# A change to a kernel

A Trainium2 kernel in Tile for eight cores. Each change is traced through the code before it is run; then its result is given, and at the end why.

## The inputs

From the reference program:

~~~python
kernel_name = 'mk_vit_tower_postln_d1_tok_img768_r4_ac5911'
~~~

The reference program's inputs, by name, type and shape, before any split over the cores:

~~~text
x: bfloat16 [32, 64, 64, 3]
L0_tok_W: bfloat16 [768, 192]
L0_tok_b: bfloat16 [192]
L0_tok_pos_emb: bfloat16 [16, 192]
L0_attn_Wq: bfloat16 [192, 192]
L0_attn_bq: bfloat16 [192]
L0_attn_Wk: bfloat16 [192, 192]
L0_attn_bk: bfloat16 [192]
L0_attn_Wv: bfloat16 [192, 192]
L0_attn_bv: bfloat16 [192]
L0_attn_Wout: bfloat16 [192, 192]
L0_attn_bout: bfloat16 [192]
L0_ffn_W1: bfloat16 [8, 192, 768]
L0_ffn_b1: bfloat16 [8, 768]
L0_ffn_W2: bfloat16 [8, 768, 192]
L0_ffn_b2: bfloat16 [8, 192]
L0_ffn_Wr: bfloat16 [192, 8]
L0_ffn_br: bfloat16 [8]
~~~

## The kernel

This version passes the check below.

~~~python
import numpy as np
import concourse.bass as bass
from concourse import mybir
BF = mybir.dt.bfloat16
F32 = mybir.dt.float32
AF = mybir.ActivationFunctionType
ALU = mybir.AluOpType
AX = mybir.AxisListType
ALLC = ("core_a", "core_b", "hbm")
GROUPS = [list(range(8))]
BANK = 2048
def input_shard_spec():
    return {
        "x": (None, ("core_a", "core_b"), "hbm", None),
        "L0_tok_pos_emb": (ALLC, None),
        "L0_ffn_W1": (ALLC, None, None),
        "L0_ffn_b1": (ALLC, None),
        "L0_ffn_W2": (ALLC, None, None),
    }
WARM = [18, 0, 9, 12, 0, 0, 3]
def _consts():
    c = np.zeros((128, 18), np.float32)
    p = np.arange(128)
    c[:, 0] = (p // 16) % 2 == 0
    c[:, 1] = (p // 16) % 2 == 1
    c[:, 2:18] = (p[:, None] % 16) == np.arange(16)[None, :]
    return c
def _bf16(v):
    bits = np.array([v], np.float32).view(np.uint32) & np.uint32(0xFFFF0000)
    return float(bits.view(np.float32)[0])
def kernel(tc, ins, outs):
    nc = tc.nc
    ET = mybir.EngineType
    consts = nc.inline_tensor(_consts(), name="consts")
    with tc.sbuf_pool(name="sb", bufs=1) as sb, tc.psum_pool(name="ps", bufs=1) as ps:
        with tc.manual_schedule(engines={ET.PE, ET.Activation, ET.DVE, ET.Pool}):
            _emit(tc, nc, ins, outs, consts, sb, ps)
def _emit(tc, nc, ins, outs, consts, sb, ps):
    def S(name, shape, dt=BF):
        return sb.tile(shape, dt, name=name)
    def P(name, shape, bank, dt=F32):
        return ps.tile(shape, dt, name=name, offset=bank * BANK)
    cst = S("cst", [128, 18], F32)
    ident = S("ident", [128, 128])
    X = S("X", [128, 4, 2, 48])
    Wtok = S("Wtok", [99, 4, 2, 192])
    xT = S("xT", [99, 2, 4, 64])
    Wnat = [S(f"Wnat{i}", [96, 2, 193 if i == 3 else 192]) for i in range(4)]
    WT = [S(f"WT{i}", [97, 2, 192]) for i in range(4)]
    Wr = S("Wr", [128, 2, 8])
    brr = S("brr", [64, 8])
    W1a = S("W1a", [128, 768])
    W1b = S("W1b", [128, 768])
    b1p = S("b1p", [128, 768])
    ones = S("ones", [128, 512])
    W2 = S("W2", [128, 6, 192])
    b2r = S("b2r", [128, 192])
    names = ["L0_attn_Wk", "L0_attn_Wq", "L0_attn_Wv", "L0_attn_Wout"]
    bnames = ["L0_attn_bk", "L0_attn_bq", "L0_attn_bv", "L0_attn_bout"]
    def ldW(i):
        nc.sync.dma_start(out=Wnat[i][:, :, 0:192], in_=ins[names[i]].rearrange("(t p) e -> p t e", p=96))
    nc.sync.dma_start(out=X[:].rearrange("p r w c -> p (r w c)"), in_=ins["x"].rearrange("i (g r) w c -> (i g) (r w c)", g=4))
    ldW(1)
    Wtd = ins["L0_tok_W"].rearrange("(g p r) e -> p g (r e)", g=4, r=2)
    for g in (0, 2):
        nc.sync.dma_start(out=Wtok[0:96, g : g + 2].rearrange("p g r e -> p g (r e)"), in_=Wtd[:, g : g + 2])
    ldW(0)
    ldW(2)
    nc.sync.dma_start(out=cst[:], in_=consts[:, :])
    nc.sync.dma_start(out=WT[0][96:97, 1, :], in_=ins[bnames[0]][:].unsqueeze(0))
    ldW(3)
    W1d = ins["L0_ffn_W1"][0]
    nc.sync.dma_start(out=W1a[:], in_=W1d[0:128, :])
    nc.sync.dma_start(out=W1b[0:64, :], in_=W1d[128:192, :])
    nc.sync.dma_start(out=W1b[64:128, :], in_=W1d[128:192, :])
    nc.sync.dma_start(out=W2[:], in_=ins["L0_ffn_W2"][0].rearrange("(p k) d -> p k d", k=6))
    C3 = S("C3", [96, 2, 192])
    nc.vector.memset(ident[:], 0.0)
    nc.vector.memset(xT[96:99, 1, 3, :], 1.0)
    nc.gpsimd.dma_start(out=Wtok[96:98, 3, 1, :], in_=ins["L0_tok_pos_emb"][:, :])
    nc.gpsimd.dma_start(out=Wtok[98:99, 3, 1, :], in_=ins["L0_tok_b"][:].unsqueeze(0))
    nc.gpsimd.affine_select(
        out=ident[:], in_=ident[:], compare_op=ALU.not_equal, fill=1.0, base=0, pattern=[[-1, 128]], channel_multiplier=1
    )
    nc.gpsimd.tensor_copy(
        xT[96:98, 1, 3, :].rearrange("p (w i) -> p w i", w=2), ident[96:98, 96:98].unsqueeze(2).to_broadcast([2, 2, 32])
    )
    for i in (1, 2):
        nc.gpsimd.dma_start(out=WT[i][96:97, 1, :], in_=ins[bnames[i]][:].unsqueeze(0))
    hT = S("hT", [97, 2, 64])
    attnT = S("attnT", [97, 2, 64])
    hsA = S("hsA", [128, 64])
    hsB = S("hsB", [128, 64])
    everyA = [S(f"everyA{h}", [128, 8, 32]) for h in range(2)]
    everyB = S("everyB", [128, 8, 64])
    Vx = S("Vx", [128, 6, 4, 17])
    Wx = S("Wx", [128, 480])
    econst = S("econst", [64, 8], F32)
    junk = S("junk", [128, 128])
    nc.vector.memset(junk[:], 0.0)
    dps = [P(f"dp{b}", [128, 128], b) for b in (3, 1, 0, 5)]
    def warm(n, w=0, cols=128):
        for _ in range(n):
            nc.tensor.matmul(dps[w][0:cols], junk[:, 0:cols], junk[:], start=True, stop=True)
    nc.vector.memset(hT[96:97, 1, :], 1.0)
    nc.vector.memset(attnT[96:97, 1, :], 1.0)
    nc.vector.memset(Vx[:], 0.0)
    for g in range(4):
        nc.vector.memset(Vx[32 * g : 32 * g + 32, :, g, 16], 1.0)
    nc.vector.memset(ones[:], 1.0)
    A = S("A", [128, 8, 16])
    nc.vector.memset(A[64:128], 0.0)
    nc.vector.memset(C3[:], -1.0 / 64)
    nc.gpsimd.affine_select(
        out=C3[:], in_=C3[:], compare_op=ALU.not_equal, fill=191.0 / 64, base=0, pattern=[[96, 2], [-1, 192]], channel_multiplier=1
    )
    nc.gpsimd.dma_start(
        out=Wnat[3][:, :, 192:193], in_=ins[bnames[3]].rearrange("(t p o) -> p t o", t=2, o=1), allow_slow_non_contiguous=True
    )
    nc.gpsimd.dma_start(out=b2r[:], in_=ins["L0_ffn_b2"][:, :].unsqueeze(1).to_broadcast([8, 16, 192]))
    maskS = cst[0:96, 0:2]
    maskD = cst[0:64, 2:18]
    nc.scalar.preload_act_table_set("exp_and_friends")
    nc.scalar.copy(b1p[:].rearrange("p (a b) -> p a b", a=6), junk[:].unsqueeze(1).to_broadcast([128, 6, 128]))
    nc.sync.dma_start(out=b1p[0:1, :], in_=ins["L0_ffn_b1"][:, :])
    nc.sync.dma_start(out=Wr[:, 0, :], in_=ins["L0_ffn_Wr"][0:128, :])
    nc.sync.dma_start(out=Wr[0:64, 1, :], in_=ins["L0_ffn_Wr"][128:192, :])
    nc.sync.dma_start(out=brr[:], in_=ins["L0_ffn_br"][:].unsqueeze(0).to_broadcast([64, 8]))
    warm(WARM[0])
    X2 = [S(f"X2{w}", [128, 192]) for w in range(2)]
    xps = [P(f"xps{r}", [96, 2, 128], r, BF) for r in range(2)]
    for w in range(2):
        nc.vector.tensor_copy(X2[w][:].rearrange("p (r c) -> p r c", r=4), X[:, :, w, :])
    for r in range(2):
        for w in range(2):
            for c in range(0, 96, 32):
                nc.tensor.transpose(xps[r][c : c + 32, w, :], X2[w][:, r + 2 * c : r + 2 * c + 63 : 2], ident[:])
    for g in (0, 2):
        for r in range(2):
            src = xps[r][:].rearrange("p w (i g) -> p g w i", g=4)[:, g : g + 2]
            dst = xT[0:96, r, g : g + 2].rearrange("p g (w i) -> p g w i", w=2)
            if r == 1:
                nc.scalar.copy(dst, src)
            else:
                nc.vector.tensor_copy(dst, src)
    epsc = S("epsc", [128, 2])
    nc.vector.memset(epsc[:], 0.0)
    for col, left in enumerate((np.sqrt(192 * 9e-5), np.sqrt(192 * 1e-5))):
        for row in (0, 32, 64):
            part = _bf16(left)
            nc.vector.memset(epsc[row : row + 1, col : col + 1], part)
            left -= part
    nc.vector.memset(Wx[:], 0.0)
    nc.vector.memset(econst[:], float(np.e))
    def wtrans(i, tiles, blocks=((0, 0), (0, 1), (1, 0), (1, 1))):
        for ti, to in blocks:
                for c in range(0, 96, 32):
                    nc.tensor.transpose(
                        tiles[ti][c : c + 32, to * 96 : to * 96 + 96],
                        Wnat[i][:, to, ti * 96 + c : ti * 96 + c + 32],
                        ident[0:96, 0:96],
                    )
    def kk(t):
        return 96 + t
    wq = P("wq", [96, 2, 192], 6, BF)
    wk = [P(f"wk{i}", [96, 192], 5 + i, BF) for i in range(2)]
    wv = P("wv", [96, 2, 192], 3, BF)
    wo = P("wo", [97, 2, 192], 4)
    wtrans(1, [wq[:, 0], wq[:, 1]])
    nc.scalar.copy(WT[1][0:96], wq[:])
    warm(WARM[1])
    hps = [P("hps0", [96, 64], 2), P("hps1", [96, 64], 7)]
    order = [(g, r) for gg in (0, 2) for r in (0, 1) for g in (gg, gg + 1)]
    def emb(t, i):
        g, r = order[i]
        n = 99 if i == 7 else 96
        for c in range(0, 96, 32):
            nc.tensor.matmul(
                hps[t][c : c + 32, :],
                Wtok[0:n, g, r, t * 96 + c : t * 96 + c + 32],
                xT[0:n, r, g, :],
                start=i == 0,
                stop=i == 7,
            )
    for i in (0, 2, 4):
        for t in range(2):
            emb(t, i)
            emb(t, i + 1)
    for i in (6, 7):
        for t in range(2):
            emb(t, i)
    nc.vector.tensor_copy(hT[0:96, 0, :], hps[0][:])
    nc.scalar.copy(hT[0:96, 1, :], hps[1][:])
    wtrans(0, wk)
    nc.scalar.copy(WT[0][0:96, 0], wk[0][:])
    nc.vector.tensor_copy(WT[0][0:96, 1], wk[1][:])
    kps = [P(f"kps{t}", [96, 64], (0, 2)[t]) for t in range(2)]
    qps = [P(f"qps{t}", [96, 64], (1, 4)[t]) for t in range(2)]
    qTm = [S(f"qTm{t}", [96, 2, 64]) for t in range(2)]
    kT = [S(f"kT{t}", [96, 64]) for t in range(2)]
    def proj(i, dst):
        for to in range(2):
            for t in range(2):
                for c in range(0, 96, 32):
                    nc.tensor.matmul(
                        dst[to][c : c + 32],
                        WT[i][0 : kk(t), t, to * 96 + c : to * 96 + c + 32],
                        hT[0 : kk(t), t, :],
                        start=t == 0,
                        stop=t == 1,
                    )
    proj(1, [qps[0][:], qps[1][:]])
    for t in range(2):
        nc.vector.tensor_tensor(
            out=qTm[t][:],
            in0=qps[t][:].unsqueeze(1).to_broadcast([96, 2, 64]),
            in1=maskS.unsqueeze(2).to_broadcast([96, 2, 64]),
            op=ALU.mult,
        )
    wtrans(2, [wv[:, 0], wv[:, 1]], ((0, 0),))
    proj(0, [kps[0][:], kps[1][:]])
    wtrans(2, [wv[:, 0], wv[:, 1]], ((0, 1), (1, 0), (1, 1)))
    for t in range(2):
        nc.scalar.copy(kT[t][:], kps[t][:])
    nc.vector.tensor_copy(WT[2][0:96], wv[:])
    def vproj():
        for hh in range(2):
            for t in range(2):
                nc.tensor.matmul(
                    vps[64 * hh : 64 * hh + 64, :],
                    hT[0 : kk(t), t, :],
                    WT[2][0 : kk(t), t, hh * 96 : hh * 96 + 96],
                    start=t == 0,
                    stop=t == 1,
                )
    vps = P("vps", [128, 96], 2)
    rps = P("rps", [64, 193], 3)
    sps = P("sps", [128, 3, 512], 5)
    for hh in range(2):
        for w in range(2):
            g = 2 * hh + w
            for j in range(3):
                for p in range(2):
                    nc.tensor.matmul(
                        sps[32 * g : 32 * g + 32, j, 32 * p : 32 * p + 32],
                        qTm[hh][32 * j : 32 * j + 32, p, 32 * w : 32 * w + 32],
                        kT[hh][32 * j : 32 * j + 32, 32 * w : 32 * w + 32],
                        start=True,
                        stop=True,
                    )
    vproj()
    for t in range(2):
        nc.tensor.matmul(rps[:, 0:192], hT[0:96, t, :], C3[:, t, :], start=t == 0, stop=False)
    nc.tensor.matmul(rps[:, 192:193], ones[:, 0:64], epsc[:, 0:1], start=False, stop=False)
    for ti in range(2):
        for to in range(2):
            nc.tensor.matmul(
                wo[:, ti, :], Wnat[3][:, to, ti * 96 : ti * 96 + 97], C3[:, to, :], start=to == 0, stop=to == 1
            )
    sview = sps[:, :, 0:64].rearrange("p j (s k) -> p s j k", s=2)
    smax = [S(f"smax{i}", [128, 3], F32) for i in range(2)]
    sd = [S(f"sd{i}", [128, 3, 32], F32) for i in range(2)]
    E = [S(f"E{i}", [128, 96]) for i in range(2)]
    PT = [S(f"PT{i}", [128, 96]) for i in range(2)]
    avp = [P(f"avp{i}", [96, 4, 17], i) for i in range(2)]
    rec = [S(f"rec{i}", [96, 4], F32) for i in range(2)]
    an = S("an", [96, 4, 2, 16])
    def vcopy(g):
        nc.scalar.copy(Vx[32 * g : 32 * g + 32, :, g, 0:16], vps[32 * g : 32 * g + 32, :].rearrange("p (h d) -> p h d", d=16))
    for i in range(2):
        nc.vector.tensor_reduce(out=smax[i][:], in_=sview[:, i], axis=AX.X, op=ALU.max)
    for i in range(2):
        nc.vector.tensor_tensor(
            out=sd[i][:], in0=sview[:, i], in1=smax[i][:].unsqueeze(2).to_broadcast([128, 3, 32]), op=ALU.subtract
        )
    for g in range(3):
        vcopy(g)
    for i in range(2):
        nc.scalar.activation(E[i][:], sd[i][:].rearrange("p j k -> p (j k)"), AF.Exp, scale=0.25)
    vcopy(3)
    nc.scalar.copy(WT[3][:], wo[:])
    nc.scalar.preload_act_table_set("sqrt_and_friends")
    warm(WARM[2], 1)
    for i in range(2):
        nc.vector.transpose(PT[i][:], E[i][:])
    for i in range(2):
        for j in range(3):
            nc.tensor.matmul(
                avp[i][32 * j : 32 * j + 32], PT[i][:, 32 * j : 32 * j + 32], Vx[:, 2 * j + i, :, :], start=True, stop=True
            )
    warm(WARM[3], 3)
    for i in range(2):
        nc.vector.reciprocal(rec[i][:], avp[i][:, :, 16])
    for i in range(2):
        nc.vector.tensor_tensor(
            out=an[:, :, i, :], in0=avp[i][:, :, 0:16], in1=rec[i][:].unsqueeze(2).to_broadcast([96, 4, 16]), op=ALU.mult
        )
    for t in range(2):
        nc.vector.transpose(attnT[0:96, t, :], an[:, 2 * t : 2 * t + 2].rearrange("p g s d -> p (g s d)"))
    for t in range(2):
        for c in (0, 32):
            nc.tensor.matmul(
                rps[c : c + 32, 0:192], attnT[0 : kk(t), t, c : c + 32], WT[3][0 : kk(t), t, :], start=False, stop=t == 1
            )
    fps = [P(f"fps{k}", [128, 512], (4, 5, 6, 7, 2, 3)[k]) for k in range(6)]
    b1v = b1p[:].rearrange("d (p k) -> d k p", k=6)
    def bias(k):
        nc.tensor.matmul(fps[k][:], b1v[:, k, :], ones[:], start=True, stop=False)
    for k in range(4):
        bias(k)
    warm(WARM[4], 3)
    def rstd_of(src, cent, nm):
        sq = S("sq" + nm, [64, 193])
        ss = S("ss" + nm, [64, 1], F32)
        std = S("std" + nm, [64, 1], F32)
        rstd = S("rstd" + nm, [64, 1], F32)
        nc.scalar.activation(sq[:], src, AF.Square, accum_out=ss[:])
        nc.scalar.activation(std[:], ss[:], AF.Sqrt, scale=1.0 / 192)
        nc.vector.tensor_copy(cent, src[:, 0:192])
        nc.vector.reciprocal(rstd[:], std[:])
        return rstd
    rc = S("rc", [64, 192])
    rstd = rstd_of(rps[:], rc[:], "a")
    dg = S("dg", [64, 64])
    nc.vector.tensor_scalar(out=dg[:], in0=ident[0:64, 0:64], scalar1=rstd[:], scalar2=None, op0=ALU.mult)
    tpA = P("tpA", [128, 64], 1)
    tpB = P("tpB", [128, 64], 0)
    nc.tensor.matmul(tpA[:], rc[:, 0:128], dg[:], start=True, stop=True)
    nc.tensor.matmul(tpB[0:64, :], rc[:, 128:192], dg[:], start=True, stop=True)
    nc.tensor.matmul(tpB[64:128, :], rc[:, 128:192], dg[:], start=True, stop=True)
    nc.scalar.copy(hsA[:], tpA[:])
    nc.vector.tensor_copy(hsB[:], tpB[:])
    nc.scalar.preload_act_table_set("gelu_apprx_tanh_and_others")
    with tc.collective(
        replica_groups=GROUPS, shared_outs=[everyA[0][:], everyA[1][:], everyB[:]], sems=3, stream="x"
    ) as cc:
        for i, (e, h) in enumerate(((everyA[0], hsA[:, 0:32]), (everyA[1], hsA[:, 32:64]), (everyB, hsB[:]))):
            inc = cc.remote_dma_broadcast_einops(e[:], h, remote_sem=cc.sems[i], repeat="R p f -> S p R f")
        for i, e in enumerate((everyA[0], everyA[1], everyB)):
            cc.wait_inc(cc.sems[i], inc, acquire=[e[:]])
    w2m = S("w2m", [128, 7], F32)
    W2c = S("W2c", [128, 6, 192])
    b2c = S("b2c", [128, 192])
    nc.vector.reduce_sum(w2m[:, 0:3], W2[:, 0:3], axis=AX.X)
    bias(4)
    bias(5)
    warm(WARM[5], 2)
    lps = P("lps", [64, 8], 1)
    nc.tensor.matmul(lps[:], hsA[:], Wr[:, 0, :], start=True, stop=False)
    nc.tensor.matmul(lps[:], hsB[0:64, :], Wr[0:64, 1, :], start=False, stop=True)
    warm(WARM[6], 2)
    lg = S("lg", [64, 8], F32)
    top = S("top", [64, 8], F32)
    ld = S("ld", [64, 8], F32)
    ee = S("ee", [64, 8], F32)
    esum = S("esum", [64, 1], F32)
    erec = S("erec", [64, 1], F32)
    gm = S("gm", [64, 8], F32)
    nc.vector.tensor_tensor(out=lg[:], in0=lps[:], in1=brr[:], op=ALU.add)
    nc.vector.max(top[:], lg[:])
    nc.vector.tensor_scalar(out=ld[:], in0=lg[:], scalar1=top[:, 0:1], scalar2=None, op0=ALU.subtract)
    nc.gpsimd.tensor_tensor(out=ee[:], in0=econst[:], in1=ld[:], op=ALU.pow)
    nc.vector.reduce_sum(w2m[:, 3:6], W2[:, 3:6], axis=AX.X)
    nc.vector.reduce_sum(w2m[:, 6:7], b2r[:], axis=AX.X)
    nc.vector.tensor_scalar(out=w2m[:], in0=w2m[:], scalar1=1.0 / 192, scalar2=None, op0=ALU.mult)
    for k in range(6):
        nc.vector.tensor_scalar(out=W2c[:, k, :], in0=W2[:, k, :], scalar1=w2m[:, k : k + 1], scalar2=None, op0=ALU.subtract)
    nc.vector.reduce_sum(esum[:], ee[:], axis=AX.X)
    nc.vector.reciprocal(erec[:], esum[:])
    nc.vector.scalar_tensor_tensor(out=gm[:], in0=lg[:], scalar=top[:, 1:2], in1=ee[:], op0=ALU.is_ge, op1=ALU.mult)
    nc.vector.scalar_tensor_tensor(
        out=A[0:64],
        in0=gm[:].unsqueeze(2).to_broadcast([64, 8, 16]),
        scalar=erec[:],
        in1=maskD.unsqueeze(1).to_broadcast([64, 8, 16]),
        op0=ALU.mult,
        op1=ALU.mult,
    )
    nc.vector.tensor_scalar(out=b2c[:], in0=b2r[:], scalar1=w2m[:, 6:7], scalar2=None, op0=ALU.subtract)
    Wf = S("Wf", [128, 64])
    dgp = S("dgp", [64, 64])
    nc.vector.tensor_copy(
        dgp[:].rearrange("p (h w a) -> p w h a", h=2, w=2), dg[:].rearrange("p (w h a) -> p w h a", w=2, h=2)
    )
    hid = S("hid", [128, 6, 512])
    pieces = ((0, 1), (2,), (3,))
    ysb = [S(f"ysb{i}", [128, len(p), 192]) for i, p in enumerate(pieces)]
    z = [S(f"z{i}", [128, len(p), 192]) for i, p in enumerate(pieces)]
    where = {m: (i, p.index(m)) for i, p in enumerate(pieces) for m in p}
    yps = [P(f"yps{m}", [128, 192], (0, 1, 4, 5)[m]) for m in range(4)]
    W1av = W1a[:].rearrange("d (p k) -> d k p", k=6)
    W1bv = W1b[:].rearrange("d (p k) -> d k p", k=6)
    def passA(k, h):
        nc.tensor.matmul(
            fps[k][:].rearrange("p (s w i) -> p s w i", s=8, w=2)[:, :, h, :], W1av[:, k, :], everyA[h][:], start=False, stop=k >= 2 and h == 1
        )
    def passB(pr):
        for i in range(2):
            h = slice(64 * i, 64 * i + 64)
            nc.tensor.matmul(fps[2 * pr + i][:], W1bv[h, 2 * pr + i, :], everyB[h], start=False, stop=pr == 0)
    def gelu(k):
        nc.scalar.activation(
            hid[:, k, :].rearrange("p (m s a) -> p s m a", m=4, s=8),
            fps[k][:].rearrange("p (s m a) -> p s m a", s=8, m=4),
            AF.Gelu_apprx_tanh,
        )
    def ffn2(k, ms=range(4)):
        for m in ms:
            nc.tensor.matmul(yps[m][:], hid[:, k, m * 128 : m * 128 + 128], W2c[:, k, :], start=k == 0, stop=k == 5)
    for h in range(2):
        for k in range(2):
            passA(k, h)
    passB(0)
    gelu(0)
    gelu(1)
    passB(1)
    passB(2)
    for k in (2, 3, 4):
        passA(k, 0)
        passA(k, 1)
        gelu(k)
    ffn2(0)
    passA(5, 0)
    passA(5, 1)
    gelu(5)
    ffn2(1)
    ffn2(2)
    wps2 = P("wps2", [128, 128], 6)
    nc.tensor.matmul(wps2[:, 0:64], A[:].rearrange("p r a -> p (r a)"), ident[:, 0:64], start=True, stop=True)
    nc.vector.tensor_copy(
        Wf[:].rearrange("p (h w a) -> p w h a", h=2, w=2), wps2[:, 0:64].rearrange("p (w h a) -> p w h a", w=2, h=2)
    )
    for lo, x, src in ((0, 240, wps2[:, 0:96]), (96, 48, wps2[:, 16:48])):
        nc.vector.tensor_copy(
            Wx[:, lo : lo + 2 * x].rearrange("p (m x) -> p m x", m=2)[:, :, 0:16],
            src.rearrange("p (m x) -> p m x", m=2)[:, :, 0:16],
        )
    for m in range(4):
        for k in (3, 4, 5):
            ffn2(k, [m])
        i, o = where[m]
        if m % 2 == 0:
            nc.vector.tensor_copy(ysb[i][:, o, :], yps[m][:])
        else:
            nc.scalar.copy(ysb[i][:, o, :], yps[m][:])
    nc.scalar.preload_act_table_set("sqrt_and_friends")
    cps = P("cps", [64, 193], 7)
    nc.tensor.matmul(cps[:, 0:192], dgp[:], rc[:], start=True, stop=False)
    nc.tensor.matmul(cps[:, 192:193], ones[:, 0:64], epsc[:, 1:2], start=False, stop=False)
    nc.tensor.matmul(cps[:, 0:192], Wf[:], b2c[:], start=False, stop=False)
    with tc.collective(replica_groups=GROUPS, shared_outs=[t[:] for t in z], sems=len(pieces), stream="x") as cc:
        for i in range(len(pieces)):
            inc = cc.remote_dma_broadcast_einops(
                z[i][:], ysb[i][:], remote_sem=cc.sems[i], rearrange="R (S a) m c -> S (R a) m c"
            )
        for i in range(len(pieces)):
            cc.wait_inc(cc.sems[i], inc, acquire=[z[i][:]])
    for m in range(4):
        i, o = where[m]
        nc.tensor.matmul(cps[:, 0:192], Wx[:, 64 * m : 64 * m + 64], z[i][:, o, :], start=False, stop=m == 3)
    cent = S("cent", [64, 192])
    rstd2 = rstd_of(cps[:], cent[:], "b")
    fin = S("fin", [64, 192])
    nc.vector.tensor_scalar(out=fin[:], in0=cent[:], scalar1=rstd2[:], scalar2=None, op0=ALU.mult)
    outr = [S(f"outr{h}", [16, 8, 2, 192]) for h in range(2)]
    with tc.collective(replica_groups=GROUPS, shared_outs=[outr[0][:], outr[1][:]], sems=2, stream="x") as cc:
        for h in range(2):
            inc = cc.remote_dma_broadcast_einops(
                outr[h][:], fin[32 * h : 32 * h + 32, :], remote_sem=cc.sems[h], repeat="R (w p) f -> S p R w f", sizes={"w": 2}
            )
        for h in range(2):
            cc.wait_inc(cc.sems[h], inc, acquire=[outr[h][:]])
    for h in range(2):
        nc.sync.dma_start(
            out=outs[0][16 * h : 16 * h + 16].rearrange("i n d -> i (n d)"), in_=outr[h][:].rearrange("p r w f -> p (r w f)")
        )
~~~

## The check

Each version is built for the chip and then run in the instruction-level simulator with its race detector on. The run must end, and the outputs must be finite and agree with the reference within bounds. A version can fail by a data race, a semaphore race, a deadlock, NaN or inf, wrong values, a read of memory that it has not written, or a refusal by the build. The simulator fills memory that was never written with NaN and refuses most reads of bytes that still belong to an earlier tile. Tile gives a tile its slot at its first write; tiles of one tag take their slots in the order in which the code first writes them, while other ready work may be reordered; a deadlock over slots is found when the kernel is built.

## Change 1, to the kernel above

~~~diff
--- before.py
+++ after.py
@@ -17,7 +17,7 @@
         "L0_ffn_b1": (ALLC, None),
         "L0_ffn_W2": (ALLC, None, None),
     }
-WARM = [18, 0, 9, 12, 0, 0, 3]
+WARM = [18, 0, 0, 0, 2, 0, 2]
 def _consts():
     c = np.zeros((128, 18), np.float32)
     p = np.arange(128)
@@ -51,6 +51,7 @@
     brr = S("brr", [64, 8])
     W1a = S("W1a", [128, 768])
     W1b = S("W1b", [128, 768])
+    b1c = S("b1c", [128, 6])
     b1p = S("b1p", [128, 768])
     ones = S("ones", [128, 512])
     W2 = S("W2", [128, 6, 192])
@@ -123,6 +124,7 @@
     nc.scalar.preload_act_table_set("exp_and_friends")
     nc.scalar.copy(b1p[:].rearrange("p (a b) -> p a b", a=6), junk[:].unsqueeze(1).to_broadcast([128, 6, 128]))
     nc.sync.dma_start(out=b1p[0:1, :], in_=ins["L0_ffn_b1"][:, :])
+    nc.sync.dma_start(out=b1c[:], in_=ins["L0_ffn_b1"].rearrange("o (p k) -> (o p) k", k=6))
     nc.sync.dma_start(out=Wr[:, 0, :], in_=ins["L0_ffn_Wr"][0:128, :])
     nc.sync.dma_start(out=Wr[0:64, 1, :], in_=ins["L0_ffn_Wr"][128:192, :])
     nc.sync.dma_start(out=brr[:], in_=ins["L0_ffn_br"][:].unsqueeze(0).to_broadcast([64, 8]))
@@ -302,13 +304,14 @@
             nc.tensor.matmul(
                 rps[c : c + 32, 0:192], attnT[0 : kk(t), t, c : c + 32], WT[3][0 : kk(t), t, :], start=False, stop=t == 1
             )
-    fps = [P(f"fps{k}", [128, 512], (4, 5, 6, 7, 2, 3)[k]) for k in range(6)]
+    fpp = [P(f"fpp{i}", [128, 2, 512], 4 + 2 * i) for i in range(2)]
+    fps = [fpp[k // 2][:, k % 2, :] for k in range(4)] + [P(f"fps{k}", [128, 512], k - 2)[:] for k in (4, 5)]
     b1v = b1p[:].rearrange("d (p k) -> d k p", k=6)
     def bias(k):
-        nc.tensor.matmul(fps[k][:], b1v[:, k, :], ones[:], start=True, stop=False)
-    for k in range(4):
-        bias(k)
-    warm(WARM[4], 3)
+        nc.tensor.matmul(fps[k], b1v[:, k, :], ones[:], start=True, stop=False)
+    bias(0)
+    bias(1)
+    warm(WARM[4], 2)
     def rstd_of(src, cent, nm):
         sq = S("sq" + nm, [64, 193])
         ss = S("ss" + nm, [64, 1], F32)
@@ -342,12 +345,11 @@
     W2c = S("W2c", [128, 6, 192])
     b2c = S("b2c", [128, 192])
     nc.vector.reduce_sum(w2m[:, 0:3], W2[:, 0:3], axis=AX.X)
-    bias(4)
-    bias(5)
-    warm(WARM[5], 2)
+    bias(2)
     lps = P("lps", [64, 8], 1)
     nc.tensor.matmul(lps[:], hsA[:], Wr[:, 0, :], start=True, stop=False)
     nc.tensor.matmul(lps[:], hsB[0:64, :], Wr[0:64, 1, :], start=False, stop=True)
+    bias(3)
     warm(WARM[6], 2)
     lg = S("lg", [64, 8], F32)
     top = S("top", [64, 8], F32)
@@ -390,20 +392,27 @@
     yps = [P(f"yps{m}", [128, 192], (0, 1, 4, 5)[m]) for m in range(4)]
     W1av = W1a[:].rearrange("d (p k) -> d k p", k=6)
     W1bv = W1b[:].rearrange("d (p k) -> d k p", k=6)
+    def tok(k):
+        return fps[k].rearrange("p (m s a) -> p s m a", m=4, s=8)
     def passA(k, h):
         nc.tensor.matmul(
-            fps[k][:].rearrange("p (s w i) -> p s w i", s=8, w=2)[:, :, h, :], W1av[:, k, :], everyA[h][:], start=False, stop=k >= 2 and h == 1
+            tok(k)[:, :, 2 * h : 2 * h + 2],
+            W1av[:, k, :],
+            everyA[h][:].rearrange("p s (m a) -> p s m a", m=2),
+            start=False,
+            stop=k >= 2 and h == 1,
         )
     def passB(pr):
         for i in range(2):
             h = slice(64 * i, 64 * i + 64)
-            nc.tensor.matmul(fps[2 * pr + i][:], W1bv[h, 2 * pr + i, :], everyB[h], start=False, stop=pr == 0)
+            nc.tensor.matmul(
+                tok(2 * pr + i), W1bv[h, 2 * pr + i, :], everyB[h].rearrange("p s (m a) -> p s m a", m=4), start=pr == 2, stop=pr == 0
+            )
     def gelu(k):
-        nc.scalar.activation(
-            hid[:, k, :].rearrange("p (m s a) -> p s m a", m=4, s=8),
-            fps[k][:].rearrange("p (s m a) -> p s m a", s=8, m=4),
-            AF.Gelu_apprx_tanh,
-        )
+        if k < 4:
+            nc.scalar.activation(hid[:, k : k + 2, :], fpp[k // 2][:], AF.Gelu_apprx_tanh)
+        else:
+            nc.scalar.activation(hid[:, k, :], fps[k], AF.Gelu_apprx_tanh, bias=b1c[:, k : k + 1])
     def ffn2(k, ms=range(4)):
         for m in ms:
             nc.tensor.matmul(yps[m][:], hid[:, k, m * 128 : m * 128 + 128], W2c[:, k, :], start=k == 0, stop=k == 5)
@@ -412,19 +421,18 @@
             passA(k, h)
     passB(0)
     gelu(0)
-    gelu(1)
     passB(1)
     passB(2)
-    for k in (2, 3, 4):
+    for k in (2, 3):
+        passA(k, 0)
+        passA(k, 1)
+    gelu(2)
+    for k in (4, 5):
         passA(k, 0)
         passA(k, 1)
         gelu(k)
     ffn2(0)
-    passA(5, 0)
-    passA(5, 1)
-    gelu(5)
     ffn2(1)
-    ffn2(2)
     wps2 = P("wps2", [128, 128], 6)
     nc.tensor.matmul(wps2[:, 0:64], A[:].rearrange("p r a -> p (r a)"), ident[:, 0:64], start=True, stop=True)
     nc.vector.tensor_copy(
@@ -435,9 +443,10 @@
             Wx[:, lo : lo + 2 * x].rearrange("p (m x) -> p m x", m=2)[:, :, 0:16],
             src.rearrange("p (m x) -> p m x", m=2)[:, :, 0:16],
         )
+    for k in (2, 3, 4):
+        ffn2(k)
     for m in range(4):
-        for k in (3, 4, 5):
-            ffn2(k, [m])
+        ffn2(5, [m])
         i, o = where[m]
         if m % 2 == 0:
             nc.vector.tensor_copy(ysb[i][:, o, :], yps[m][:])
~~~

### Trace

1. The hunks in order:
 - `WARM` becomes `[18, 0, 0, 0, 2, 0, 2]`. Sites 2 and 3 drop to zero, site 4 rises to 2 and site 6 falls to 2.
 - A new SBUF tile `b1c` [128, 6] in bf16 is filled by one sync DMA from `L0_ffn_b1`.
 - `fps0..3` become halves of `fpp0` (banks 4,5) and `fpp1` (banks 6,7). `fps4` and `fps5` stay on banks 2 and 3.
 - `bias(0)` and `bias(1)` stay early, and `warm(WARM[4], 3)` becomes `warm(WARM[4], 2)`.
 - `bias(4)`, `bias(5)` and `warm(WARM[5], 2)` go. `bias(2)` and `bias(3)` move to either side of the `lps` matmuls.
 - `passA` and `passB` write through `tok(k)`. `passB(2)` has `start=True`.
 - `gelu` covers two k at once for k<4, and uses a `b1c` bias for k=4,5.
 - The FFN issue order changes, and `ffn2(2..4)` precede the `ffn2(5, [m])` loop.

2. Who writes `b1c`, and in what order? `ins["L0_ffn_b1"].rearrange("o (p k) -> (o p) k", k=6)` on [1, 768] gives [128, 6], so row p holds b1[6p .. 6p+5]. `W1av` is `"d (p k) -> d k p"`, so output partition p of slice k is hidden unit 6p+k. `b1c[:, k : k + 1]` therefore matches. The DMA is on the sync queue and contiguous per row, with no cast: the row DMA from the same tensor into bf16 `b1p` shows the source dtype. The bytes are written before `gelu(4)` and tracked under that name.

3. Is a bf16 [128, 1] bias legal on ScalarE? The Trainium skill's activation-table page says bias may be a per-partition SBUF pointer, and that operands may be bf16 or fp32. It does not spell out a dtype rule for the pointer itself, so a small doubt stays.

4. Layout. `tok(k)` views column m·128 + s·16 + a as [p, s, m, a], with shape [128, 8, 4, 16]. `passA(k, 0)` writes m=0,1 and `passA(k, 1)` writes m=2,3, both [128, 8, 2, 16]. The moving operand `everyA[h]` [128, 8, 32] splits to the same shape. For `passB`, `everyB[h]` [64, 8, 64] splits to [64, 8, 4, 16].
 The old code wrote column s·64 + h·32 + i and `gelu` permuted it to m·128 + s·16 + a with 64s + 16m + a as the source. For h=1, i=5 the old source is 64s+37, so m=2, a=5. The new write goes to m=2, a=5 directly. Same result in `hid`; the layout holds.

5. Accumulation flags.
 - k=0,1: `bias` has start, then `passA` twice, then `passB(0)` with stop. Each is in its own bank (4, 5).
 - k=2,3: `bias` start, `passB(1)`, `passA(k,0)`, and `passA(k,1)` with stop, in banks 6, 7.
 - k=4,5: `passB(2)` has `start=True` over all 512 columns of bank 2 or 3, and `passA` follows without it. No zero bias row is needed, since `b1c` supplies it.
 No second group opens in any of these banks between start and stop. `passB` with i=0 and i=1 uses different row halves but different banks. Sums are right.

6. `gelu(0)` reads `fpp[0]` [128, 2, 512], 4 KiB per partition over two banks. The advanced-details page says one instruction may read several PSUM banks. It comes after `passB(0)` in code. `gelu(2)` follows `passA(3,1)`. `hid[:, k : k + 2, :]` has the same [128, 2, 512] shape. `ffn2(0..5)` visits k in order for each m, with start at 0 and stop at 5.

7. Bank reuse after `fpp`. `yps2` and `yps3` (banks 4,5) are first written in `ffn2(0)`, after `gelu(0)`, the last reader of `fpp0`. `wps2` (6) and `cps` (7) come after `gelu(2)`. `fps4` (2) follows `vps`, whose last reader is `vcopy(3)`. `fps5` (3) follows `rps`, last read in `rstd_of`. Early `fpp0` follows `sps` and `wo`, both consumed by then. No interleaving here.

8. Now the warm tiles. `dps = [P(f"dp{b}", ..., b) for b in (3, 1, 0, 5)]`, so index 2 is the single tile `dp0` at bank 0. With the new `WARM`, which sites run?
 - Site 0: 18 writes to `dp3`, before `wv` and `rps` use bank 3. Closed.
 - Site 4: `warm(2, 2)` makes two writes to `dp0`, after `bias(1)`.
 - Site 6: `warm(2, 2)` makes two further writes to `dp0`, after `bias(3)`.

9. What lies between sites 4 and 6 on bank 0? `tpB = P("tpB", [128, 64], 0)`, written by two matmuls into `tpB[0:64, :]` and `tpB[64:128, :]`, then read by `nc.vector.tensor_copy(hsB[:], tpB[:])`. So the PE order is: `dp0` ×2, `tpA`, `tpB` ×2, `bias(2)`, `lps` ×2, `bias(3)`, `dp0` ×2.
 The slot chain on bank 0 is `avp0` → `dp0` (first write at site 4) → `tpB` → `yps0`. `tpB` takes bank 0 at its first write, which needs `dp0` released. The release of a tile depends on all its accessors, and two of them are the site-6 matmuls.

10. Can the site-6 matmuls run ahead of `tpB`? The body is inside `tc.manual_schedule(engines={ET.PE, ...})`, which reads as fixing the written order for PE. The site-6 writes therefore stand behind `tpB` on the same engine. They wait on `tpB` by queue position, and `tpB` waits on them by slot. That is a cycle.

11. Did the version before have the same shape? There site 4 had count 0 and site 5 had count 0. `dp0` was first written at site 6 with 3, after `tpB` was read, and `dp5` only at site 3 with 12, before `fps1` took bank 5. `dp1` was written only at site 2, before `avp1`. Every warm tile then had one unbroken lifetime on its bank. The cycle is new: it comes from site 4 being non-zero on `dps[2]` while site 6 is non-zero on the same tile.

12. Could fixed-offset tiles instead be ordered only by address overlap? Then site 6 would simply write over `tpB` after its read, and no value would change, since `dp0` is never read. The printed lines do not show the pool's handling of `offset=`. Under the stated slot rule the re-use of a tile after another has taken its bytes does not close.

13. Weighing. The layout, flags, bias mapping and bank order of the FFN change are sound, and the bf16 bias pointer is a minor doubt. The first fault met is the slot cycle on bank 0 between `dp0` and `tpB`, fixed by the PE order and found at build. Expected outcome: a deadlock. The remaining chance of passing rests on offset tiles not holding their bytes until the last access.

Verdict before the run: it deadlocks (chance of passing: 35 in 100).

### Result

The version deadlocked.

~~~text
concourse.bass_interp.DeadlockException: Deadlock detected!
Tile tpB_471 (needed by I-473, InstMatmult from kernel.py::332) is waiting for a slot of tag 'offset=0 bytes=2048 bufs=1 align_bytes=32' of pool 'ps' (bufs=1); all of that tag's slots are held by dp0_162.
If the tiles on a line above must be live at the same time, raise bufs= for their tag or give some of them another tag.
If tiles on the same bytes must be live at the same time, give one of them other bytes, for example with offset= or a larger ring window.
Core 0, ins I-474, InstMatmult from kernel.py::333 deadlocked waiting for instruction I-473, InstMatmult from kernel.py::332 to start in instruction I-474
Core 0, ins I-476, InstTensorCopy from kernel.py::335 deadlocked waiting for instruction I-473, InstMatmult from kernel.py::332 to complete in instruction I-476
Core 0, ins I-476, InstTensorCopy from kernel.py::335 deadlocked waiting for instruction I-474, InstMatmult from kernel.py::333 to complete in instruction I-476
Core 0, ins I-483, InstRemoteDMABroadcastHostgenTriggerAnt from kernel.py::341 deadlocked waiting for instruction I-476, InstTensorCopy from kernel.py::335 to complete in instruction I-483
Core 0, ins I-484, InstRemoteWaitInc from kernel.py::343 deadlocked waiting for instruction I-483, InstRemoteDMABroadcastHostgenTriggerAnt from kernel.py::341 to start in instruction I-484
Core 0, ins I-485, InstRemoteWaitInc from kernel.py::343 deadlocked waiting for instruction I-484, InstRemoteWaitInc from kernel.py::343 to start in instruction I-485
Core 0, ins I-486, InstRemoteWaitInc from kernel.py::343 deadlocked waiting for instruction I-483, InstRemoteDMABroadcastHostgenTriggerAnt from kernel.py::341 to complete in instruction I-486
Core 0, ins I-486, InstRemoteWaitInc from kernel.py::343 deadlocked waiting for instruction I-485, InstRemoteWaitInc from kernel.py::343 to start in instruction I-486
[cut]
~~~

## Trying a fix

Steps 9 to 11 hold: `tpB_471` (I-473) waits for bank 0, the `offset=0` tag held by `dp0_162`, whose site-6 writes queue behind it. Site 4 needs a bank free until `tpA`; bank 1 through `dps[1]` is, while `dps[3]` would lie inside `fpp0`.

~~~diff
--- before.py
+++ after.py
@@ -312,5 +312,5 @@
     bias(0)
     bias(1)
-    warm(WARM[4], 2)
+    warm(WARM[4], 1)
     def rstd_of(src, cent, nm):
         sq = S("sq" + nm, [64, 193])
~~~

`dp1` is then written only at site 4, after the last reads of `avp1` and before `tpA`, and `dp0` only at site 6, between `tpB` and `yps0`. Both lifetimes close before the next tile on their bank. Counts and space stay the same. The remaining risk is a fault in the FFN part that the deadlock hid, such as the bf16 bias `b1c` or the two-bank `gelu`; the layout and flags recount correctly, so passing is likely. Chance of passing: 89 in 100.

The patched version passed the check.

The run confirms that both warm tiles now close before the next tile on their bank, and that the bf16 bias and the two-bank `gelu` pass the check; the patched version was not run on a chip. The patch cures the fault for the check. It gives up nothing of the change: site 4 keeps its two matmuls, and the attention matmuls that precede it already wait, through `an` and `attnT`, for the reads of `avp1`.

## Why change 1 failed

A tile placed by offset holds its bytes from its first write until its last access. Of overlapping tiles, the first writes keep program order, each waiting for the last use of the tiles written earlier. Before the change `WARM[4]` was 0 and site 4 used `dps[3]`; the other site on `dps[2]`, site 5, also had count 0. So `dp0` was touched at site 6 alone.

On a chip. The build stops while the instructions are being ordered, so no program exists and nothing reaches a chip.

The trace in hindsight. The forecast before the run, a deadlock, was right, and steps 8 to 11 decided it. Two steps rested on something not printed. Step 10 took `manual_schedule` to fix the written order for PE; the deadlock agrees, since the site-6 matmuls, which share no data with `tpB`, did not run ahead and free the slot that `dp0_162` holds. Step 12 left open "the pool's handling of `offset=`"; the message settles it by naming a tag with one slot that is held. Step 3's doubt about the bf16 bias is settled for the build and simulator by the patched version, which keeps `b1c`. The trace named no second fault, and the passing run showed none.

To carry over. When a change turns on another use of a scratch PSUM tile, list its first and last access and every other tile on the same bytes that is first written between them. Such a tile's first write waits for that last access, so the last access must not itself have to come after that write, whether by an engine's written order or through a data dependence.
